# A change to a kernel

A Trainium2 kernel in raw Bass for eight cores. Each change is traced through the code before it is run; then its result is given, and at the end why.

## The inputs

From the reference program:

~~~python
kernel_name = 'mk_seq_preln_d1_jaxref_1024_10f608'
def setup_inputs(seed: int = 0):
    np.random.seed(seed)
    _w = jnp.asarray
    def _L0_attn_setup():
        import jax, jax.numpy as jnp
        import numpy as np
        DIM = 1024
        HEADS = 16
        DHEAD = 64
        INNER = HEADS * DHEAD
        B, N = (1, 2048)
        ROPE_BASE = 10000.0
        LN_EPS = 1e-05
        def rope_tables(seq_len, d, dtype):
            theta = 1.0 / ROPE_BASE ** (jnp.arange(0, d, 2, dtype=dtype) / d)
            pos = jnp.arange(seq_len, dtype=dtype)
            freqs = pos[:, None] * theta[None, :]
            emb = jnp.concatenate([freqs, freqs], axis=-1)
            return (jnp.cos(emb), jnp.sin(emb))
        def apply_rotary(x, cos, sin):
            x1, x2 = (x[..., ::2], x[..., 1::2])
            x_rot = jnp.stack([-x2, x1], axis=-1).reshape(x.shape)
            return x * cos + x_rot * sin
        key = jax.random.key(seed)
        ks = jax.random.split(key, 6)
        x = jax.random.normal(ks[0], (B, N, DIM), dtype=jnp.float32)
        gamma = jnp.ones((DIM,), dtype=jnp.float32)
        Wq = jax.random.normal(ks[1], (DIM, INNER), dtype=jnp.float32) * 0.02
        Wkv = jax.random.normal(ks[2], (DIM, 2 * INNER), dtype=jnp.float32) * 0.02
        W_bilinear = jnp.eye(DHEAD, dtype=jnp.float32)[None] + jax.random.normal(ks[3], (HEADS, DHEAD, DHEAD), dtype=jnp.float32) * 0.02
        Wo = jax.random.normal(ks[4], (INNER, DIM), dtype=jnp.float32) * 0.02
        return {'x': x, 'gamma': gamma, 'Wq': Wq, 'Wkv': Wkv, 'W_bilinear': W_bilinear, 'Wo': Wo}
    _L0_attn_in = _L0_attn_setup()
    def _L0_ffn_setup():
        import jax, jax.numpy as jnp
        import numpy as np
        B, S, D, H, E, K = (4, 1024, 1024, 2048, 8, 2)
        key = jax.random.key(seed)
        ks = jax.random.split(key, 5)
        s = 0.02
        return {'x': jax.random.normal(ks[0], (B, S, D), jnp.float32), 'W1': jax.random.normal(ks[1], (E, H, D), jnp.float32) * s, 'b1': jnp.zeros((E, H), jnp.float32), 'W2': jax.random.normal(ks[2], (E, D, H), jnp.float32) * s, 'b2': jnp.zeros((E, D), jnp.float32), 'Wg': jax.random.normal(ks[3], (E, D), jnp.float32) * s, 'bg': jnp.zeros((E,), jnp.float32)}
    _L0_ffn_in = _L0_ffn_setup()
    _d = {
        "L0_attn_x": _L0_attn_in["x"],
        "L0_attn_gamma": _L0_attn_in["gamma"],
        "L0_attn_Wq": _L0_attn_in["Wq"],
        "L0_attn_Wkv": _L0_attn_in["Wkv"],
        "L0_attn_W_bilinear": _L0_attn_in["W_bilinear"],
        "L0_attn_Wo": _L0_attn_in["Wo"],
        "L0_ffn_W1": _L0_ffn_in["W1"],
        "L0_ffn_b1": _L0_ffn_in["b1"],
        "L0_ffn_W2": _L0_ffn_in["W2"],
        "L0_ffn_b2": _L0_ffn_in["b2"],
        "L0_ffn_Wg": _L0_ffn_in["Wg"],
        "L0_ffn_bg": _L0_ffn_in["bg"],
    }
    _x0 = _d["L0_attn_x"]
    _d["L0_attn_x"] = jax.random.normal(jax.random.fold_in(jax.random.key(seed), 1), (4, 4096, 1024), dtype=_x0.dtype)
    del _x0
    return _d
~~~

## The kernel

This version passes the check below. Parts that the changes do not touch are left out, as marked.

~~~python
import itertools
import numpy as np
import ml_dtypes
from contextlib import ExitStack
import concourse.bass as bass
import concourse.mybir as mybir
from concourse.bass_utils import run_bass_kernel_spmd
F32 = mybir.dt.float32
BF16 = mybir.dt.bfloat16
U32 = mybir.dt.uint32
AF = mybir.ActivationFunctionType
ALU = mybir.AluOpType
AX = mybir.AxisListType
SEQ = 4096
OWN = 2048
D = 1024
# ... lines 17 to 19 left out
HID = 2048
NEXP = 8
EPS = 1e-5
SHIFT = 40.0
CAP = 640
NJ = CAP // 128
NY = 4
# ... lines 27 to 32 stand in the diff
SBUF_BYTES = 207 * 1024
class Arena:
    def __init__(self, nc, st):
        self.words = SBUF_BYTES // 4
        self.t = st.enter_context(nc.sbuf_tensor("arena", [128, self.words], F32))
        self.off = 0
        self.marks = []
    def _alloc(self, bytes_pp):
        off = (self.off + 63) // 64 * 64
        assert off + bytes_pp <= SBUF_BYTES, f"arena overflow: {off}+{bytes_pp}"
        self.off = off + bytes_pp
        return off
    def f32(self, cols, rows=128):
        off = self._alloc(cols * 4)
        return self.t[0:rows, off // 4: off // 4 + cols]
    def bf16(self, cols, rows=128):
        off = self._alloc(cols * 2 + (cols * 2) % 4)
        nw = (cols * 2 + 3) // 4
        return self.t[0:rows, off // 4: off // 4 + nw].bitcast(BF16)[:, 0:cols]
    def u32(self, cols):
        return self.f32(cols).bitcast(U32)
# ... lines 54 to 56 left out
        self.off = self.marks.pop()
# ... lines 58 to 64 left out
def build_nc():
# ... lines 66 to 76 left out
    b2 = dt("b2", [NEXP, D], F32, kind="ExternalInput").ap()
# ... lines 78 to 89 left out
    xbuf = dt("xbuf", [NEXP * OWN, XW // 2], F32).ap()
    aod = dt("aod", [7, 128, OWN], BF16).ap()
    w1h = dt("w1h", [NEXP, 128, 8 * HID], BF16).ap()
    w2h = dt("w2h", [NEXP, 128, 16 * D], BF16).ap()
    out = dt("out", [OWN + CAP, D], F32, kind="ExternalOutput").ap()
    with ExitStack() as st:
        S = Sems(nc, st)
        A = Arena(nc, st)
        PB = st.enter_context(nc.psum_tensor("PB", [128, 4096], F32))
        pb = [PB[:, i * 512:(i + 1) * 512] for i in range(8)]
# ... lines 100 to 102 left out
        c_ones128b = A.bf16(128)
# ... lines 104 to 109 left out
        c_iota = A.f32(40)
        c_tok = A.u32(16)
# ... lines 112 to 115 left out
        s_bias = A.f32(NPAIR)
        s_nm = A.f32(4)
        s_bv = A.f32(16, rows=1)
# ... lines 119 to 124 stand in the diff
        a_wk = A.bf16(D)
        a_wq = A.bf16(D)
        a_wv = A.bf16(2 * D)
        a_raw = [A.bf16(512) for _ in range(3)]
        a_t1 = [A.bf16(512) for _ in range(3)]
        a_sw = [A.bf16(512) for _ in range(3)]
        a_qr = [A.bf16(512) for _ in range(2)]
        a_sqk = [A.bf16(512) for _ in range(4)]
        a_sqq = [A.bf16(512) for _ in range(4)]
# ... lines 134 to 148 left out
        A.off = base + 135 * KB
        a_xnT = A.bf16(8 * SEQ).rearrange("p (d t) -> p d t", t=SEQ)
        A.off = base
# ... lines 152 to 155 left out
        A.off = base + 131 * KB
# ... lines 157 to 161 left out
        f_ms = A.bf16(128)
# ... lines 163 to 170 left out
        f_cnt = A.f32(2)
# ... lines 172 to 176 left out
        A.off = base + 135 * KB
        a_aoT = A.bf16(8 * OWN)
        xr_w = A.f32(16 * XW // 2)
        f_xr = xr_w.bitcast(BF16).rearrange("p (m f) -> p m f", f=XW)
        f_tail = xr_w.rearrange("p (m f) -> p m f", f=XW // 2)[:, :, D // 2:D // 2 + 4]
        assert A.off <= SBUF_BYTES, A.off
        A.off = base + 99 * KB
        f_w1 = [A.bf16(8 * HID), None]
        A.off = base + 49 * KB
        f_w2 = [A.bf16(16 * D), None]
# ... lines 187 to 192 stand in the diff
        assert A.off <= p_off + NP * 2048
        A.off = k1_off
        n_x += [A.f32(D) for _ in range(2)]
        A.off = v1_off
        n_x += [A.f32(D) for _ in range(4)]
        assert A.off <= v1_end
# ... lines 199 to 281 left out
        UNITS = len(unit_no)
# ... lines 283 to 289 left out
                evac[u] = "fe", n_fe
        def emptied(e, q, kind, i):
            sem, count = evac[unit_no[q, kind, i]]
# ... lines 293 to 299 stand in the diff
        def pieces_of(q):
            for kind, i in units_of(q) if q < 8 else units_of_end():
                for piece in range(pieces_in(kind, i)):
                    yield kind, i, piece, piece == pieces_in(kind, i) - 1
        def piece_count(q):
            return sum(1 for _ in pieces_of(q))
# ... lines 306 to 312 left out
        def piece_pe(e, q, kind, i, piece, last):
# ... lines 314 to 316 left out
            bank = pb[6 + u % 2]
# ... lines 318 to 333 left out
            elif kind == "v":
# ... lines 335 to 338 left out
                for d in (piece % 4 * 2, piece % 4 * 2 + 1):
                    for h in range(2):
                        tok = tile * 128 + h * 64
# ... lines 342 to 369 left out
            if last:
                r.then_inc(S["fu"], 1)
        def weights_dve(e, q):
            gam = c_gamma.unsqueeze(2).broadcast_to((128, 8, 128))
            for k, (w, name) in enumerate(((a_wq, "wq"), (a_wk, "wk"))):
                e.wait_ge(S[name], 16 * (q + 1))
                w3 = w.rearrange("p (d f) -> p d f", d=8)
                e.tensor_tensor(out=w3, in0=w3, in1=gam, op=ALU.mult).then_inc(S["wsc"], 1)
# ... lines 378 to 385 left out
        def unit_dve(e, q, kind, i):
# ... lines 387 to 393 left out
            bank = pb[6 + u % 2]
# ... lines 395 to 433 left out
        def turn_dve(e, q, kind, i, toks):
# ... lines 435 to 441 left out
            if kind == "r":
# ... lines 443 to 449 left out
                elif q:
                    e.wait_ge(S["fu"], unit_no[q - 1, "n", 1] + 1)
                e.tensor_tensor(out=a_sqk[i % 4], in0=a_kT[q % 2][:, toks],
                                in1=a_kT[q % 2][:, toks], op=ALU.mult).then_inc(S["sqk"], 1)
            else:
                if 4 * q + i >= 2:
                    pq, pi = (4 * q + i - 2) // 4, (4 * q + i - 2) % 4
                    e.wait_ge(S["fu"], unit_no[pq, "b", pi] + 1)
                e.tensor_tensor(out=a_qr[i % 2], in0=a_t1[n % 3], in1=a_sw[n % 3],
                                op=ALU.add).then_inc(S["qr"], 1)
        def swap_dma(e, q, kind, i):
# ... lines 461 to 468 left out
            even, odd, _ = swap_sems(n)
# ... lines 470 to 487 left out
        def end_piece_pe(e, kind, i, piece, bank):
            m, oh = i // 2, i % 2
            if kind == "o":
# ... lines 491 to 495 left out
                for h in range(2):
                    tok = piece * OWN + m * 128 + h * 64
# ... lines 498 to 501 left out
            if kind == "l":
                e.wait_ge(S["quo"], 29 + m // 4)
                for h in range(2):
                    tok = 7 * OWN + m * 128 + h * 64
# ... lines 506 to 526 left out
            po = bank[:, 0:32]
            e.matmul(po, c_tri, f_ms[:, g * 32:(g + 1) * 32], start=True, stop=False)
            for m in range(4 * g):
                e.matmul(by_tile(po), c_ones128b,
                         f_ms[:, m * 8:(m + 1) * 8].unsqueeze(1).broadcast_to((128, 4, 8)),
                         start=False, stop=False)
            for t in range(3):
                m = 4 * g + t
# ... lines 535 to 540 stand in the diff
                                 start=(m == 0), stop=(m == 15))
            return r
        def end_unit_dve(e, kind, i):
# ... lines 544 to 554 left out
            bank = pb[6 + u % 2]
            if kind == "o":
                m, oh = i // 2, i % 2
                half = r_x[m % NR][:, oh * 512:(oh + 1) * 512]
                if oh == 0:
                    e.wait_ge(S[f"rx{m % NR}"], 16 * (m // NR + 1))
                e.wait_ge(S["fu"], u + 1)
                e.tensor_tensor(out=half, in0=half, in1=bank, op=ALU.add).then_inc(S["fe"], 1)
            elif kind == "l":
                m, oh = i // 2, i % 2
                half = r_x[m % NR][:, oh * 512:(oh + 1) * 512]
                emptied(e, 8, "o", i)
                e.wait_ge(S["fu"], u + 1)
                e.tensor_tensor(out=half, in0=half, in1=bank, op=ALU.add).then_inc(S["fe"], 1)
# ... lines 569 to 571 left out
                e.bn_stats(f_st[m % 2][:, oh * 6:oh * 6 + 6], half).then_inc(S["lst"], 1)
# ... lines 573 to 578 left out
            elif kind == "g":
                sl = slice(i * 8, (i + 1) * 8)
                e.wait_ge(S["fu"], u + 1)
                e.tensor_tensor(out=f_lg[:, sl], in0=bank[:, 0:8], in1=c_bg,
                                op=ALU.add).then_inc(S["fe"], 1)
                emptied(e, 8, "g", i)
# ... lines 585 to 587 left out
                if i % 4 == 3:
                    choose_dve(e, i // 4)
            else:
# ... lines 591 to 599 stand in the diff
                                op=ALU.add).then_inc(S["fe"], 1)
# ... lines 601 to 607 stand in the diff
            v, half, z, s1, s2 = f_rt[0], f_rt[1], f_rt[2:6], f_rt[6], f_rt[7]
            done = 12 * c
            if k == 0:
# ... lines 611 to 613 left out
                e.tensor_scalar(out=v, in0=f_mv[c % 2][:, 1:8:2], scalar1=EPS, scalar2=None,
                                op0=ALU.add).then_inc(S["lrt"], 1)
                e.wait_ge(S["lrt"], done + 1)
                e.tensor_scalar(out=half.bitcast(U32), in0=v.bitcast(U32), scalar1=1,
                                scalar2=None, op0=ALU.logical_shift_right).then_inc(S["lrt"], 1)
                e.wait_ge(S["lrt"], done + 2)
                e.tensor_scalar(out=z[0].bitcast(U32), in0=half.bitcast(U32), scalar1=-1.0,
                                scalar2=GUESS, op0=ALU.mult, op1=ALU.add).then_inc(S["lrt"], 1)
# ... lines 622 to 624 left out
            e.wait_ge(S["lrt"], done)
            e.tensor_tensor(out=s1, in0=v, in1=z[k - 1], op=ALU.mult).then_inc(S["lrt"], 1)
            e.wait_ge(S["lrt"], done + 1)
            e.scalar_tensor_tensor(out=s2, in0=s1, scalar=-1.0, in1=z[k - 1], op0=ALU.mult,
                                   op1=ALU.mult).then_inc(S["lrt"], 1)
            e.wait_ge(S["lrt"], done + 2)
            e.scalar_tensor_tensor(out=z[k], in0=s2, scalar=3.0 * factor * factor, in1=z[k - 1],
                                   op0=ALU.add, op1=ALU.mult).then_inc(S["lrt"], 1)
        def apply_end_dve(e, m):
            e.wait_ge(S["lrt"], 12 * (m // 4) + 12)
            k = m % 4
            e.tensor_scalar(out=f_xr[:, m, 0:D], in0=r_x[m % NR],
                            scalar1=f_mv[m // 4 % 2][:, 2 * k:2 * k + 1],
                            scalar2=f_rt[5][:, k:k + 1], op0=ALU.subtract,
                            op1=ALU.mult).then_inc(S["lap"], 1)
        def choose_dve(e, g):
            m0, c0 = 4 * g, 32 * g
# ... lines 642 to 651 left out
            e.tensor_tensor(out=by_tile(f_m2[:, csl]), in0=it, in1=over8(f_e[:, 16 + m0:20 + m0]),
                            op=ALU.is_equal).then_inc(S["gm"], 1)
            e.wait_ge(S["gm"], g + 1)
            e.tensor_tensor(out=f_ms[:, csl], in0=f_m1[:, csl], in1=f_m2[:, csl],
                            op=ALU.add).then_inc(S["gms"], 1)
        def weigh_dve(e, g):
# ... lines 658 to 660 left out
            e.tensor_scalar(out=f_ex[:, m0:m0 + 4], in0=f_dl[:, m0:m0 + 4], scalar1=1.0,
                            scalar2=None, op0=ALU.add).then_inc(S["gw"], 1)
# ... lines 663 to 665 left out
            e.tensor_tensor(out=f_w[:, w2c], in0=f_w[:, w1c], in1=f_dl[:, m0:m0 + 4],
                            op=ALU.mult).then_inc(S["gw"], 1)
# ... lines 668 to 672 left out
        def place_dve(e, g):
            m0, csl = 4 * g, slice(32 * g, 32 * g + 32)
            emptied(e, 8, "p", g)
            for k, mk in enumerate((f_m1, f_m2)):
                n = g * 2 + k
                e.tensor_tensor(out=f_pr, in0=f_p2, in1=mk[:, csl], op=ALU.mult).then_inc(
                    S["gpr"], 1)
                e.wait_ge(S["gpr"], n + 1)
                e.tensor_reduce(f_df[:, 4 * k:4 * k + 4], by_tile(f_pr), axis=AX.X,
                                op=ALU.add).then_inc(S["gdf"], 1)
# ... lines 683 to 685 left out
        def turned_act(e, m):
            u = unit_no[8, "x", m]
            e.wait_ge(S["fu"], u + 1)
            if m >= 2:
                e.wait_ge(S["fu"], unit_no[8, "g", m - 2] + 1)
# ... lines 691 to 696 left out
        def shift_dve(e, q, u, bank):
            def v(k):
                return s_bv[0:1, k:k + 1]
            e.tensor_reduce(s_bv[0:1, 0:2], bank[0:1, 0:256].rearrange("p (k t) -> p k t", k=2),
                            axis=AX.X, op=ALU.max).then_inc(S["fe"], 1)
# ... lines 702 to 709 left out
            for k in range(2):
                y, done = v(4 + 3 * k), 10 * q + 3 + 3 * k
# ... lines 712 to 770 left out
        def first_values_pe(e, tile):
            j, half = tile // 2, tile % 2
# ... lines 773 to 1003 left out
        def attn_act(e):
# ... lines 1005 to 1007 left out
            for n in range(1024):
# ... lines 1009 to 1012 left out
                if n >= NP:
                    e.wait_ge(S["av"], n - NP + 1)
# ... lines 1015 to 1022 left out
            e.wait_ge(S["av"], 1024)
            e.wait_ge(S["ss"], 256)
            e.wait_ge(S["quo"], 31)
            e.activation(out=a_av, in_=pb[4], func=AF.Copy).then_inc(S["aex"], 1)
            e.wait_ge(S["cast"], 16 * 16 * NEXP)
            e.dma_start(out=f_w2[0], in_=w2h[0]).then_inc(S["wa2"], 16)
# ... lines 1029 to 1035 left out
        def divide_dve(e, c, k):
            p, qc = c // 4, c % 4
            if k == 0:
                e.wait_ge(S["av"], 32 * (c + 1))
                if c:
                    e.wait_ge(S["quo"], c)
                if c < 31:
                    e.tensor_copy(a_av, pb[4]).then_inc(S["aev"], 1)
                e.wait_ge(S["ss"], 8 * (c + 1))
                e.tensor_copy(a_rec[64:128, :], pb[5][0:64, :]).then_inc(S["sx"], 1)
                e.wait_ge(S["sx"], c + 1)
                e.tensor_tensor(out=a_rec[64:128, :], in0=a_rec[64:128, :], in1=pb[5][64:128, :],
                                op=ALU.add).then_inc(S["sev"], 1)
# ... lines 1049 to 1065 left out
            if c >= 27:
                dst = a_aoT[:, p * OWN + qc * 512:p * OWN + (qc + 1) * 512]
                if c == 27:
                    e.wait_ge(S["fu"], unit_no[7, "z", 0] + 1)
# ... lines 1070 to 1074 left out
            e.tensor_tensor(out=dst, in0=a_av, in1=a_rec, op=ALU.mult).then_inc(S["quo"], 1)
        def attn_dve(e):
            for p in range(NPAIR):
                if p < 7:
                    weights_dve(e, p + 1)
# ... lines 1080 to 1085 stand in the diff
                    c = n // 32 - 1
                    if off == 20:
                        values_weights_dve(e, p + 1)
                    if c >= 0 and n % 32 in divide_at(c):
                        divide_dve(e, c, divide_at(c).index(n % 32))
                    for kind, i, piece, last in steps[off]:
                        if last and p < 7:
                            unit_dve(e, p + 1, kind, i)
                        elif last:
                            end_unit_dve(e, kind, i)
            rest = [(kind, i) for kind, i, piece, last in left if last]
            early = [k for k, (kind, i) in enumerate(rest) if kind == "l" and i >= 24][0]
# ... lines 1098 to 1103 left out
        def attn_sp(e):
# ... lines 1105 to 1126 left out
            e.wait_ge(S["fu"], unit_no[7, "z", 0] + 1)
# ... lines 1128 to 1130 left out
            for m in range(16):
                if m == 4:
                    e.wait_ge(S["av"], 7 * 128)
                    e.wait_ge(S["cast"], 16 * 16 * NEXP)
                    e.dma_start(out=f_w1[0], in_=w1h[0]).then_inc(S["wa1"], 16)
                emptied(e, 8, "l", 2 * m + 1)
                e.dma_start(out=out[m * 128:(m + 1) * 128, :], in_=r_x[m % NR]).then_inc(
                    S[f"ow{m % NR}"], 16)
                if m + NR < 16:
                    e.wait_ge(S["lap"], m + 1)
# ... lines 1141 to 1146 stand in the diff
        def end_pool(e):
            e.wait_ge(S["fu"], unit_no[7, "n", 1] + 1)
            e.dma_start(out=r_wo, in_=wo[:]).then_inc(S["wo"], 16)
            e.wait_ge(S["fill"], 16 * NEXP)
            e.wait_ge(S["gtok"], 1)
            for g in range(4):
                e.wait_ge(S["lap"], 4 * (g + 1))
                e.wait_ge(S["gw"], 4 * (g + 1))
                e.wait_ge(S["gdu"], 2 * (g + 1))
# ... lines 1156 to 1167 stand in the diff
                attn_sp(e)
            def pool(e):
                e.dma_start(out=c_wbt, in_=wbt2[:]).then_inc(S["wbt"], 16)
# ... lines 1171 to 1174 left out
                for q in range(1, NPAIR):
                    weights_pool(e, q)
                    e.wait_ge(S["fu"], unit_no[q - 1, "n", 1] + 1)
# ... lines 1178 to 1194 left out
            blk.sync(sp)
            blk.gpsimd(pool)
            blk.scalar(act)
# ... lines 1198 to 1219 stand in the diff
        g_comb = A.f32(128)
        g_comb2 = A.f32(128)
        A.off = base + 135 * KB
        g_lnT = A.bf16(8 * OWN)
        g_hT = A.bf16(16 * 512)
        g_b2 = [A.f32(D) for _ in range(2)]
        g_t = A.f32(D)
# ... lines 1227 to 1245 stand in the diff
        def uses(b, n):
            return (n + NY - 1 - b) // NY
        def slots_pool(e, cap):
            for ex in range(NEXP):
                for j in range(NJ):
                    k = ex * NJ + j
                    e.wait_ge(S["yb"], k + 1)
                    if j == 0:
                        for b in range(NY):
                            e.wait_ge(S[f"ysc{b}"], 16 * uses(b, k))
                        if ex == 0:
                            stored(e)
                    rows = 128 if j < 4 else cap - 512
                    e.indirect_dma_start(
                        out=out[:], out_offset=bass.IndirectOffsetOnAxis(
                            ap=f_tok[ex % 2][0:rows, j:j + 1], axis=0),
                        in_=f_y[k % NY][0:rows, :], in_offset=None,
# ... lines 1263 to 1272 stand in the diff
            for d in range(8):
                r = e.transpose(pbV[k % 2][:, d * rows:(d + 1) * rows],
                                f_rowb[0:rows, j, d * 128:(d + 1) * 128],
                                c_ident[0:rows, 0:rows])
            r.then_inc(S["xtr"], 1)
        def turn_slots_act(e, ex, j, cap):
            k = ex * NJ + j
            rows = 128 if j < 4 else cap - 512
            e.wait_ge(S["xtr"], k + 1)
            if j == 0 and ex:
                e.wait_ge(S["hmm"], 32 * ex)
            e.activation(out=f_xT[:, 0:8 * cap].rearrange("p (d c) -> p d c", d=8)[
                :, :, j * 128:j * 128 + rows],
# ... lines 1286 to 1301 stand in the diff
                        if g == 0 and hf == 0 and ex:
                            e.wait_ge(S["ymm"], 2 * NJ * ex)
# ... lines 1304 to 1312 stand in the diff
                    e.dma_start(out=f_w1[ex % 2], in_=w1h[ex + 2]).then_inc(
# ... lines 1314 to 1390 stand in the diff
                    for oh in range(2):
                        k = t * 2 + oh
                        e.wait_ge(S["ymm"], k + 1)
                        src, at = pb[4 + k % 4][0:rows, :], slice(0, rows)
                        if rows == 64:
                            at = slice(oh * 64, (oh + 1) * 64)
                            src = pb[4 + k % 4][at, :]
# ... lines 1398 to 1410 stand in the diff
                    S["drs"], 16)
            e.wait_ge(S["gtr"], 16)
            for ex in range(NEXP):
                if ex >= 2:
                    e.wait_ge(S["dyev"], 32 * (ex - 1))
                e.dma_start(out=g_b2[ex % 2],
                            in_=b2[ex:ex + 1, :].broadcast_to((128, D))).then_inc(
                                S[f"db2{ex % 2}"], 16)
            for m in range(16):
                e.wait_ge(S["dyev"], 7 * 32 + 2 * (m + 1))
                e.dma_start(out=out[m * 128:(m + 1) * 128, :], in_=g_res[m]).then_inc(
# ... lines 1422 to 1428 stand in the diff
                e.wait_ge(S["dyev"], ex * 32)
                e.dma_start(out=f_w2[0], in_=w2t[ex]).then_inc(S["dw2"], 16)
        def dense_act(e):
            for ex in range(NEXP):
                for tc in range(4):
                    for hf in range(16):
                        n = (ex * 4 + tc) * 16 + hf
                        e.wait_ge(S["dhmm"], n + 1)
                        if hf == 0 and n:
                            e.wait_ge(S["dymm"], (ex * 4 + tc) * 8)
                        e.activation(out=g_hT[:, hf * 512:(hf + 1) * 512], in_=pb[hf % 4],
                                     func=AF.Relu,
                                     bias=c_b1[:, ex * 16 + hf:ex * 16 + hf + 1]).then_inc(
# ... lines 1442 to 1448 stand in the diff
                for d in range(8):
                    r = e.transpose(pbT[:, d * 128:(d + 1) * 128],
                                    f_xr[:, m, d * 128:(d + 1) * 128], c_ident)
                r.then_inc(S["gtr"], 1)
            for ex in range(NEXP):
                if ex:
                    e.wait_ge(S["dw1"], 16 * ex)
                else:
                    e.wait_ge(S["wa1"], 16)
                for tc in range(4):
# ... lines 1459 to 1474 left out
                    elif tc == 0:
                        e.wait_ge(S["wa2"], 16)
# ... lines 1477 to 1490 left out
        def dense_dve(e):
# ... lines 1492 to 1495 left out
            e.tensor_tensor(out=by_tile(g_comb2), in0=by_tile(f_m2), in1=w2b,
                            op=ALU.mult).then_inc(S["dc"], 1)
            e.wait_ge(S["dc"], 1)
            e.tensor_tensor(out=g_comb, in0=g_comb, in1=g_comb2, op=ALU.add).then_inc(S["dc"], 1)
# ... lines 1500 to 1505 left out
            for ex in range(NEXP):
                for m in range(16):
                    for oh in range(2):
# ... lines 1509 to 1516 left out
                        e.tensor_tensor(out=g_t[:, oh * 512:(oh + 1) * 512],
                                        in0=g_b2[ex % 2][:, oh * 512:(oh + 1) * 512],
                                        in1=pb[4 + (m * 2 + oh) % 4],
                                        op=ALU.add).then_inc(S["dyb"], 1)
                        e.wait_ge(S["dyb"], k + 1)
                        e.scalar_tensor_tensor(
# ... lines 1523 to 1526 left out
                            op0=ALU.mult, op1=ALU.add).then_inc(S["dyev"], 1)
# ... lines 1528 to 1607 left out
def make_in_maps(L0_attn_x, L0_attn_gamma, L0_attn_Wq, L0_attn_Wkv, L0_attn_W_bilinear,
                 L0_attn_Wo, L0_ffn_W1, L0_ffn_b1, L0_ffn_W2, L0_ffn_b2, L0_ffn_Wg,
                 L0_ffn_bg):
    C = np.ascontiguousarray
    x = np.asarray(L0_attn_x, dtype=np.float32)
    consts = _host_constants()
    A = np.asarray(L0_attn_W_bilinear, np.float32).transpose(0, 2, 1)
    wb_half = C(A.transpose(1, 0, 2).reshape(64, H * DH))
    wbt2 = np.concatenate([wb_half, wb_half], axis=0)
    shared = dict(
# ... lines 1618 to 1631 left out
        b2=C(np.asarray(L0_ffn_b2, np.float32)),
# ... lines 1633 to 1664 left out
~~~

## The check

Each version is built for the chip and then run in the instruction-level simulator with its race detector on. The run must end, and the outputs must be finite and agree with the reference within bounds. A version can fail by a data race, a semaphore race, a deadlock, NaN or inf, wrong values, a read of memory that it has not written, or a refusal by the build. The simulator fills memory that was never written with NaN and refuses most reads of bytes that still belong to an earlier tile.

## Change 1, to the kernel above

~~~diff
--- before.py
+++ after.py
@@ -27,6 +27,7 @@
 XW = D + 8
 NP = 11
 VT = 256
+EARLY = 256
 NR = 6
 KB = 1024
 GUESS = 1593424000.0
@@ -119,6 +120,8 @@
         n_st = [A.f32(12) for _ in range(4)]
         n_mv = [A.f32(4) for _ in range(4)]
         n_rs = [A.f32(6) for _ in range(4)]
+        f_pad = A.f32(8)
+        f_tot = A.f32(8)
         base = A.off = (A.off + 63) // 64 * 64
         a_cos = A.bf16(SEQ)
         a_sin = A.bf16(SEQ)
@@ -187,6 +190,22 @@
         A.off = base + 135 * KB
         f_w1[1] = A.bf16(8 * HID)
         f_w2[1] = A.bf16(16 * D)
+        A.off = base
+        f_xT = A.bf16(8 * CAP)
+        f_hT = A.bf16(16 * CAP)
+        f_y = [A.f32(D) for _ in range(NY)]
+        f_b2 = [[None, None], [None, A.f32(512)]]
+        assert A.off <= base + 49 * KB
+        A.off = base + 81 * KB
+        f_rows = A.f32(NJ * XW // 2)
+        f_rowb = f_rows.bitcast(BF16).rearrange("p (j f) -> p j f", f=XW)
+        f_rowt = f_rows.rearrange("p (j f) -> p j f", f=XW // 2)[:, :, D // 2:D // 2 + 4]
+        f_b2[0] = [A.f32(512) for _ in range(2)]
+        f_b2[1][0] = A.f32(512)
+        f_tok = [A.u32(NJ) for _ in range(2)]
+        f_wsel = [A.f32(NJ) for _ in range(2)]
+        f_wtmp = A.f32(NJ)
+        assert A.off <= base + 99 * KB
         A.off = p_off
         n_xn = [A.bf16(D) for _ in range(4)]
         n_x = [A.f32(D) for _ in range(3)]
@@ -293,7 +312,7 @@
             e.wait_ge(S[sem], count)
         FILLED = [off for off in range(6, 126) if off % 32 not in (1, 2)]
         WORK = {"b": 2.0, "n": 2.0, "t": 2.5, "z": 1.5, "w": 1.0, "r": 0.5, "s": 0.5}
-        FILLED_END = [off for off in range(21, 128) if off % 32 not in (1, 2, 3)]
+        FILLED_END = [off for off in range(20, 128) if off % 32 not in (1, 2, 3)]
         COST = {"o": 1.0, "l": 1.0, "x": 0.7, "g": 0.4, "w": 1.0, "p": 2.0, "e": 0.2, "a": 0.2}
         def pieces_in(kind, i):
             return {"k": 8, "q": 8, "v": 8, "o": 7, "x": 4, "g": 4, "w": i}.get(kind, 1)
@@ -535,6 +554,10 @@
                 r = e.matmul(by_tile(bank[:, (t + 1) * 8:32]), c_ones128b,
                              f_ms[:, m * 8:(m + 1) * 8].unsqueeze(1).broadcast_to(
                                  (128, 3 - t, 8)), start=False, stop=(t == 2))
+            if g == 2:
+                for m in range(12):
+                    r = e.matmul(bank[:, 32:40], c_ones128b, f_ms[:, m * 8:(m + 1) * 8],
+                                 start=(m == 0), stop=(m == 11))
             if g == 3:
                 for m in range(16):
                     r = e.matmul(bank[:, 32:40], c_ones128b, f_ms[:, m * 8:(m + 1) * 8],
@@ -591,9 +614,18 @@
                 if i == 3:
                     weigh_dve(e, i)
                 e.wait_ge(S["fu"], u + 1)
+                if i == 2:
+                    e.wait_ge(S["gz"], 1)
+                    e.tensor_scalar(out=f_tot[:, 0:1], in0=bank[:, 32:33], scalar1=-1.0,
+                                    scalar2=float(EARLY), op0=ALU.mult,
+                                    op1=ALU.add).then_inc(S["gpx"], 1)
+                    e.wait_ge(S["gpx"], 1)
+                    e.tensor_scalar(out=f_pad[:, 0:1], in0=f_tot[:, 0:1], scalar1=0.0,
+                                    scalar2=None, op0=ALU.max).then_inc(S["gpad"], 1)
                 if i == 3:
-                    e.tensor_reduce(f_cnt[:, 0:1], bank[:, 32:40], axis=AX.X,
-                                    op=ALU.max).then_inc(S["gcn"], 1)
+                    e.wait_ge(S["gio"], 1)
+                    e.tensor_tensor(out=f_tot, in0=bank[:, 32:40], in1=f_pad,
+                                    op=ALU.add).then_inc(S["gtt"], 1)
                 if i:
                     e.wait_ge(S["gpr"], 2 * i)
                 e.tensor_tensor(out=f_p2, in0=bank[:, 0:32], in1=c_iota[:, 8:40],
@@ -601,7 +633,16 @@
                 place_dve(e, i)
                 if i < 3:
                     weigh_dve(e, i)
-                else:
+                if i == 2:
+                    e.wait_ge(S["gpad"], 1)
+                    emptied(e, 8, "p", 2)
+                    e.tensor_scalar(out=c_iota[:, 8:40:8], in0=c_iota[:, 8:40:8],
+                                    scalar1=f_pad[:, 0:1], scalar2=None,
+                                    op0=ALU.add).then_inc(S["gio"], 1)
+                if i == 3:
+                    e.wait_ge(S["gtt"], 1)
+                    e.tensor_reduce(f_cnt[:, 0:1], f_tot, axis=AX.X,
+                                    op=ALU.max).then_inc(S["gcn"], 1)
                     e.wait_ge(S["gcn"], 1)
                     e.tensor_copy(f_flag, f_cnt[:, 0:1]).then_inc(S["flag"], 1)
         def root_end_dve(e, c, k):
@@ -1080,6 +1121,7 @@
                 else:
                     e.wait_ge(S["fu"], unit_no[7, "z", 0] + 1)
                     e.tensor_copy(f_tail[:, :, 0].bitcast(U32), c_tok).then_inc(S["gtok"], 1)
+                    e.memset(f_pad, 0.0).then_inc(S["gz"], 1)
                 steps, left = filling(p)
                 for off in range(128):
                     n = p * 128 + off
@@ -1141,6 +1183,20 @@
                     e.wait_ge(S[f"ow{m % NR}"], 16 * (m // NR + 1))
                     e.dma_start(out=r_x[m % NR], in_=x_roll[(m + NR) * 128:(m + NR + 1) * 128, :]
                                 ).then_inc(S[f"rx{m % NR}"], 16)
+            for k in range(2):
+                e.wait_ge(S[f"sc{k}"], 16 * 12)
+            e.wait_ge(S["av"], 1024)
+            e.dma_start(out=f_rows.rearrange("p (j f) -> p j f", f=XW // 2)[:, 0:EARLY // 128, :],
+                        in_=xbuf[0:EARLY, :].rearrange("(j p) f -> p j f", p=128)).then_inc(
+                            S["rowa"], 16)
+            for oh in range(2):
+                e.dma_start(out=f_b2[0][oh],
+                            in_=b2[0:1, oh * 512:(oh + 1) * 512].broadcast_to((128, 512))
+                            ).then_inc(S["b20"], 16)
+        def scattered(e):
+            for k in range(2):
+                e.wait_ge(S[f"sc{k}"], 16 * 12)
+            e.wait_ge(S["scl"], 16 * 8)
         def stored(e):
             for b in range(NR):
                 e.wait_ge(S[f"ow{b}"], 16 * ((16 + NR - 1 - b) // NR))
@@ -1156,12 +1212,12 @@
                 for m in range(4 * g, 4 * g + 4):
                     for k in range(2):
                         if g < 3 and m:
-                            e.wait_ge(S["sc"], 16 * (2 * m + k))
+                            e.wait_ge(S[f"sc{k}"], 16 * m)
                         e.indirect_dma_start(
                             out=xbuf[:], out_offset=bass.IndirectOffsetOnAxis(
                                 ap=f_du[k][:, m:m + 1], axis=0),
                             in_=xr_w[:, m * XW // 2:(m + 1) * XW // 2],
-                            in_offset=None).then_inc(S["sc"], 16)
+                            in_offset=None).then_inc(S[f"sc{k}" if g < 3 else "scl"], 16)
         with nc.Block("attn") as blk:
             def sp(e):
                 begin_sp(e)
@@ -1198,22 +1254,6 @@
             blk.tensor(pe)
             blk.vector(dve)
         A.off = base
-        f_xT = A.bf16(8 * CAP)
-        f_hT = A.bf16(16 * CAP)
-        f_y = [A.f32(D) for _ in range(NY)]
-        f_b2 = [[None, None], [None, A.f32(512)]]
-        assert A.off <= base + 49 * KB
-        A.off = base + 81 * KB
-        f_rows = A.f32(NJ * XW // 2)
-        f_rowb = f_rows.bitcast(BF16).rearrange("p (j f) -> p j f", f=XW)
-        f_rowt = f_rows.rearrange("p (j f) -> p j f", f=XW // 2)[:, :, D // 2:D // 2 + 4]
-        f_b2[0] = [A.f32(512) for _ in range(2)]
-        f_b2[1][0] = A.f32(512)
-        f_tok = [A.u32(NJ) for _ in range(2)]
-        f_wsel = [A.f32(NJ) for _ in range(2)]
-        f_wtmp = A.f32(NJ)
-        assert A.off <= base + 99 * KB
-        A.off = base
         g_res = [A.f32(D) for _ in range(12)]
         A.off = base + 81 * KB
         g_res += [A.f32(D) for _ in range(4)]
@@ -1227,19 +1267,21 @@
         assert A.off <= SBUF_BYTES, A.off
         def slots_sp(e, cap):
             part = cap - 512
-            e.wait_ge(S["sc"], 16 * 32)
+            scattered(e)
             for ex in range(NEXP):
                 if ex:
                     e.wait_ge(S["xtr"], NJ * ex)
-                    e.wait_ge(S["wsel"], ex)
-                e.dma_start(out=f_rows.rearrange("p (j f) -> p j f", f=XW // 2)[:, 0:4, :],
-                            in_=xbuf[ex * OWN:ex * OWN + 512, :].rearrange(
-                                "(j p) f -> p j f", p=128)).then_inc(S["rows"], 16)
+                    e.wait_ge(S["wsel"], ex + 1)
+                first = 0 if ex else EARLY
+                e.dma_start(out=f_rows.rearrange("p (j f) -> p j f", f=XW // 2)[
+                    :, first // 128:4, :],
+                    in_=xbuf[ex * OWN + first:ex * OWN + 512, :].rearrange(
+                        "(j p) f -> p j f", p=128)).then_inc(S["rows"], 16)
                 e.dma_start(out=f_rows.rearrange("p (j f) -> p j f", f=XW // 2)[0:part, 4, :],
                             in_=xbuf[ex * OWN + 512:ex * OWN + cap, :]).then_inc(S["rows"], 16)
                 if ex >= 2:
                     e.wait_ge(S["ya"], 2 * NJ * (ex - 1))
-                for oh in range(2):
+                for oh in range(2 if ex else 0):
                     e.dma_start(out=f_b2[ex % 2][oh],
                                 in_=b2[ex:ex + 1, oh * 512:(oh + 1) * 512].broadcast_to(
                                     (128, 512))).then_inc(S[f"b2{ex % 2}"], 16)
@@ -1263,10 +1305,17 @@
                         compute_op=ALU.add).then_inc(S[f"ysc{k % NY}"], 16)
             for b in range(NY):
                 e.wait_ge(S[f"ysc{b}"], 16 * uses(b, NEXP * NJ))
+        def group(ex, g, cap):
+            first = cap // 2 if ex else EARLY
+            return (first, cap - first) if g else (0, first)
         def turn_slots_pe(e, ex, j, cap):
             k = ex * NJ + j
             rows = 128 if j < 4 else cap - 512
-            if j == 0:
+            if k == 0:
+                e.wait_ge(S["rowa"], 16)
+            elif k == EARLY // 128:
+                e.wait_ge(S["rows"], 32)
+            elif j == 0:
                 e.wait_ge(S["rows"], 32 * (ex + 1))
             if k >= 2:
                 e.wait_ge(S["xev"], k - 1)
@@ -1286,16 +1335,19 @@
                 in_=pbV[k % 2][:, 0:8 * rows].rearrange("p (d c) -> p d c", d=8),
                 func=AF.Copy).then_inc(S["xev"], 1)
         def slots_act(e, cap):
-            half = cap // 2
             stored(e)
-            for j in range(NJ):
+            for j in range(EARLY // 128):
                 turn_slots_act(e, 0, j, cap)
-            e.wait_ge(S["fu"], UNITS)
-            e.wait_ge(S["sc"], 16 * 32)
-            e.dma_start(out=f_w1[1], in_=w1h[1]).then_inc(S["wb1"], 16)
-            e.dma_start(out=f_w2[1], in_=w2h[1]).then_inc(S["wb2"], 16)
             for ex in range(NEXP):
                 for g in range(2):
+                    c0, width = group(ex, g, cap)
+                    if ex == 0 and g == 1:
+                        for j in range(EARLY // 128, NJ):
+                            turn_slots_act(e, 0, j, cap)
+                        e.wait_ge(S["fu"], UNITS)
+                        scattered(e)
+                        e.dma_start(out=f_w1[1], in_=w1h[1]).then_inc(S["wb1"], 16)
+                        e.dma_start(out=f_w2[1], in_=w2h[1]).then_inc(S["wb2"], 16)
                     for hf in range(16):
                         n = (ex * 2 + g) * 16 + hf
                         e.wait_ge(S["hmm"], n + 1)
@@ -1304,9 +1356,9 @@
                             if ex + 1 < NEXP:
                                 e.dma_start(out=f_w2[(ex + 1) % 2], in_=w2h[ex + 1]).then_inc(
                                     S["wb2" if ex % 2 == 0 else "wa2"], 16)
-                        c = hf * cap + g * half
-                        e.activation(out=f_hT[:, c:c + half],
-                                     in_=pb[n % 4][:, 0:half], func=AF.Relu,
+                        c = hf * cap + c0
+                        e.activation(out=f_hT[:, c:c + width],
+                                     in_=pb[n % 4][:, 0:width], func=AF.Relu,
                                      bias=c_b1[:, ex * 16 + hf:ex * 16 + hf + 1]).then_inc(
                                          S["h"], 1)
                 if ex + 2 < NEXP:
@@ -1314,77 +1366,102 @@
                         S["wa1" if ex % 2 == 0 else "wb1"], 16)
                 for j in range(NJ if ex + 1 < NEXP else 0):
                     turn_slots_act(e, ex + 1, j, cap)
+        def first_layer_pe(e, ex, g, cap):
+            c0, width = group(ex, g, cap)
+            for hf in range(16):
+                n = (ex * 2 + g) * 16 + hf
+                if n >= 4:
+                    e.wait_ge(S["h"], n - 3)
+                for d in range(8):
+                    r = e.matmul(
+                        pb[n % 4][:, 0:width],
+                        f_w1[ex % 2][:, d * HID + hf * 128:d * HID + (hf + 1) * 128],
+                        f_xT[:, d * cap + c0:d * cap + c0 + width],
+                        start=(d == 0), stop=(d == 7))
+                r.then_inc(S["hmm"], 1)
+        def second_layer_pe(e, ex, j, cap):
+            done = (j + 1) * 128 <= group(ex, 0, cap)[1]
+            e.wait_ge(S["h"], ex * 32 + (16 if done else 32))
+            if j == 4 and cap == 576:
+                k = (ex * NJ + j) * 2
+                e.wait_ge(S["ya"], k - 2)
+                for hf in range(16):
+                    for oh in range(2):
+                        r = e.matmul(
+                            pb[4 + (k + oh) % 4][oh * 64:(oh + 1) * 64, :],
+                            f_hT[:, hf * cap + 512:(hf + 1) * cap],
+                            f_w2[ex % 2][:, hf * D + oh * 512:hf * D + (oh + 1) * 512],
+                            start=(hf == 0), stop=(hf == 15))
+                r.then_inc(S["ymm"], 2)
+                return
+            for oh in range(2):
+                k = (ex * NJ + j) * 2 + oh
+                if k >= 4:
+                    e.wait_ge(S["ya"], k - 3)
+                for hf in range(16):
+                    r = e.matmul(
+                        pb[4 + k % 4],
+                        f_hT[:, hf * cap + j * 128:hf * cap + (j + 1) * 128],
+                        f_w2[ex % 2][:, hf * D + oh * 512:hf * D + (oh + 1) * 512],
+                        start=(hf == 0), stop=(hf == 15))
+                r.then_inc(S["ymm"], 1)
         def slots_pe(e, cap):
-            half = cap // 2
+            early = EARLY // 128
             emptied(e, 8, "p", 3)
-            for j in range(NJ):
+            for j in range(early):
+                turn_slots_pe(e, 0, j, cap)
+            e.wait_ge(S["wa1"], 16)
+            e.wait_ge(S["xev"], early)
+            first_layer_pe(e, 0, 0, cap)
+            e.wait_ge(S["wa2"], 16)
+            for j in range(early):
+                second_layer_pe(e, 0, j, cap)
+            for j in range(early, NJ):
                 turn_slots_pe(e, 0, j, cap)
             for ex in range(NEXP):
                 wsem = "wb" if ex % 2 else "wa"
                 e.wait_ge(S[wsem + "1"], 16 * (ex // 2 + 1))
                 e.wait_ge(S["xev"], NJ * (ex + 1))
-                for g in range(2):
-                    for hf in range(16):
-                        n = (ex * 2 + g) * 16 + hf
-                        if n >= 4:
-                            e.wait_ge(S["h"], n - 3)
-                        for d in range(8):
-                            r = e.matmul(
-                                pb[n % 4][:, 0:half],
-                                f_w1[ex % 2][:, d * HID + hf * 128:d * HID + (hf + 1) * 128],
-                                f_xT[:, d * cap + g * half:d * cap + (g + 1) * half],
-                                start=(d == 0), stop=(d == 7))
-                        r.then_inc(S["hmm"], 1)
+                for g in range(2) if ex else (1,):
+                    first_layer_pe(e, ex, g, cap)
                 e.wait_ge(S[wsem + "2"], 16 * (ex // 2 + 1))
-                for j in range(NJ):
-                    e.wait_ge(S["h"], ex * 32 + (16 if (j + 1) * 128 <= half else 32))
-                    if j == 4 and cap == 576:
-                        k = (ex * NJ + j) * 2
-                        e.wait_ge(S["ya"], k - 2)
-                        for hf in range(16):
-                            for oh in range(2):
-                                r = e.matmul(
-                                    pb[4 + (k + oh) % 4][oh * 64:(oh + 1) * 64, :],
-                                    f_hT[:, hf * cap + 512:(hf + 1) * cap],
-                                    f_w2[ex % 2][:, hf * D + oh * 512:hf * D + (oh + 1) * 512],
-                                    start=(hf == 0), stop=(hf == 15))
-                        r.then_inc(S["ymm"], 2)
-                        continue
-                    for oh in range(2):
-                        k = (ex * NJ + j) * 2 + oh
-                        if k >= 4:
-                            e.wait_ge(S["ya"], k - 3)
-                        for hf in range(16):
-                            r = e.matmul(
-                                pb[4 + k % 4],
-                                f_hT[:, hf * cap + j * 128:hf * cap + (j + 1) * 128],
-                                f_w2[ex % 2][:, hf * D + oh * 512:hf * D + (oh + 1) * 512],
-                                start=(hf == 0), stop=(hf == 15))
-                        r.then_inc(S["ymm"], 1)
+                for j in range(0 if ex else early, NJ):
+                    second_layer_pe(e, ex, j, cap)
                     if ex + 1 < NEXP:
-                        if j == 1:
-                            e.wait_ge(S["h"], ex * 32 + 32)
-                            turn_slots_pe(e, ex + 1, 0, cap)
-                        elif j in (2, 3):
-                            turn_slots_pe(e, ex + 1, 2 * j - 3, cap)
-                            turn_slots_pe(e, ex + 1, 2 * j - 2, cap)
+                        e.wait_ge(S["h"], ex * 32 + 32)
+                        if ex:
+                            turns = {1: (0,), 2: (1, 2), 3: (3, 4)}.get(j, ())
+                        else:
+                            turns = {2: (0, 1), 3: (2, 3, 4)}.get(j, ())
+                        for i in turns:
+                            turn_slots_pe(e, ex + 1, i, cap)
+        def tails(e, ex, j0, j1, n):
+            e.tensor_copy(f_tok[ex % 2][:, j0:j1], f_rowt[:, j0:j1, 0].bitcast(U32)).then_inc(
+                S["tok"], 1)
+            e.scalar_tensor_tensor(out=f_wtmp[:, j0:j1], in0=f_rowt[:, j0:j1, 1],
+                                   scalar=float(ex), in1=f_rowt[:, j0:j1, 2], op0=ALU.is_equal,
+                                   op1=ALU.mult).then_inc(S["wt"], 1)
+            e.wait_ge(S["wt"], n)
+            e.tensor_tensor(out=f_wsel[ex % 2][:, j0:j1], in0=f_wtmp[:, j0:j1],
+                            in1=f_rowt[:, j0:j1, 3], op=ALU.add).then_inc(S["wsel"], 1)
         def slots_dve(e, cap):
             stored(e)
             for ex in range(NEXP):
-                e.wait_ge(S["rows"], 32 * (ex + 1))
-                if ex >= 2:
-                    for b in range(NY):
-                        e.wait_ge(S[f"ysc{b}"], 16 * uses(b, NJ * (ex - 1)))
-                e.tensor_copy(f_tok[ex % 2], f_rowt[:, :, 0].bitcast(U32)).then_inc(S["tok"], 1)
-                e.scalar_tensor_tensor(out=f_wtmp, in0=f_rowt[:, :, 1], scalar=float(ex),
-                                       in1=f_rowt[:, :, 2], op0=ALU.is_equal,
-                                       op1=ALU.mult).then_inc(S["wt"], 1)
-                e.wait_ge(S["wt"], ex + 1)
-                e.tensor_tensor(out=f_wsel[ex % 2], in0=f_wtmp, in1=f_rowt[:, :, 3],
-                                op=ALU.add).then_inc(S["wsel"], 1)
+                if ex == 0:
+                    e.wait_ge(S["rowa"], 16)
+                    tails(e, 0, 0, EARLY // 128, 1)
+                else:
+                    e.wait_ge(S["rows"], 32 * (ex + 1))
+                    if ex >= 2:
+                        for b in range(NY):
+                            e.wait_ge(S[f"ysc{b}"], 16 * uses(b, NJ * (ex - 1)))
+                    tails(e, ex, 0, NJ, ex + 2)
                 e.wait_ge(S[f"b2{ex % 2}"], 32 * (ex // 2 + 1))
                 for j in range(NJ):
                     t = ex * NJ + j
+                    if t == EARLY // 128:
+                        e.wait_ge(S["rows"], 32)
+                        tails(e, 0, t, NJ, 2)
                     if t >= NY:
                         e.wait_ge(S[f"ysc{t % NY}"], 16 * (t // NY))
                     rows = 128 if j < 4 else cap - 512
@@ -1398,13 +1475,15 @@
                         e.tensor_tensor(out=f_y[t % NY][0:rows, oh * 512:(oh + 1) * 512],
                                         in0=f_b2[ex % 2][oh][at, :],
                                         in1=src, op=ALU.add).then_inc(S["ya"], 1)
-                    e.wait_ge(S["wsel"], ex + 1)
+                    e.wait_ge(S["wsel"], 1 if t < EARLY // 128 else ex + 2)
                     e.wait_ge(S["ya"], 2 * t + 2)
                     e.tensor_scalar(out=f_y[t % NY][0:rows, :], in0=f_y[t % NY][0:rows, :],
                                     scalar1=f_wsel[ex % 2][0:rows, j:j + 1], scalar2=None,
                                     op0=ALU.mult).then_inc(S["yb"], 1)
         def dense_sp(e):
             stored(e)
+            e.wait_ge(S["rowa"], 16)
+            e.wait_ge(S["b20"], 32)
             e.wait_ge(S["fu"], UNITS)
             for m in range(16):
                 e.dma_start(out=g_res[m], in_=out[m * 128:(m + 1) * 128, :]).then_inc(
@@ -1422,7 +1501,7 @@
                     S["dout"], 16)
             e.wait_ge(S["dout"], 16 * 16)
         def dense_pool(e):
-            e.wait_ge(S["sc"], 16 * 32)
+            scattered(e)
             for ex in range(1, NEXP):
                 e.wait_ge(S["dh"], ex * 64)
                 e.dma_start(out=f_w1[0], in_=w1t[ex]).then_inc(S["dw1"], 16)
@@ -1442,7 +1521,7 @@
                                          S["dh"], 1)
         def dense_pe(e):
             emptied(e, 8, "p", 3)
-            e.wait_ge(S["sc"], 16 * 32)
+            scattered(e)
             for m in range(16):
                 if m:
                     e.wait_ge(S["dlev"], m)
~~~

### Trace

1. The diff, in order.
   - `EARLY = 256`; `f_pad` and `f_tot` (8 f32 each) go in front of `base`.
   - The expert-phase layout (`f_xT`, `f_hT`, `f_y`, `f_b2`, `f_rows`, `f_tok`, `f_wsel`) moves earlier in the source.
   - `FILLED_END` starts at 20 instead of 21.
   - Unit "p" 2 gains 12 matmuls into `bank[:, 32:40]`. DVE derives a pad from them (gz, gpx, gpad), adds it to `c_iota[:, 8:40:8]` (gio) and forms `f_tot` (gtt, gcn).
   - SP loads `f_rows[:, 0:2]` and `f_b2[0]` inside the attention block (rowa, b20).
   - Scatter semaphore `sc` splits into `sc0`, `sc1`, `scl`.
   - The slots routines run expert 0 in groups of 256 and cap-256. `tails` splits, so wt and wsel counts shift. `dense_sp` waits for rowa and b20.

2. Space. Two 32-byte tiles at 64-byte alignment move `base` by at most 128 bytes. The largest end printed is `base + 135 KB + 32 KB + 33024` bytes, 199.25 KB above base, against 207 KB. That leaves 7.75 KB for the constants, whose declarations are partly left out. No total can be formed, and the growth is small.

3. The extra matmuls, g=2. `start=(m == 0)` clears the bank's written bits after the `po` group has stopped. The Trainium skill's PSUM page says bits are cleared and data stays, so columns 0:32 remain readable. The operands `f_ms` for m=0..11 are the groups that the `po` matmuls of g=0..2 already use. `r` becomes the last matmul and carries fu; matmuls finish in program order.

4. The pad on DVE. `f_pad` is zeroed with gz; i=2 waits gz 1, writes `f_tot[:,0:1] = 256 - cnt`, waits gpx 1, writes `f_pad[:,0:1] = max(.,0)` with gpad. The bank read is finished before `f_p2` raises fe, so PE cannot refill the bank under it. Only one PSUM input is used in each instruction. Legal.

5. Does changing `c_iota` disturb group 2? Its `f_p2` reads `c_iota[:, 8:40]` and raises fe; the change waits gpad 1 and `emptied(e, 8, "p", 2)`. Columns 8, 16, 24, 32 are expert 0 in each of four tiles. Group 3 waits gio 1 before `f_tot` and `f_p2`. Closed. `f_tot` is rewritten at i=3 after its earlier reader, since gio follows gpad. The maximum waits gtt, and the flag copy waits gcn. The pad is included in the capacity test.

6. Can group 3 write into rows 0..255 of expert 0? If 12 tiles gave 384 tokens, the pad is 0 and the next position is 384; if they gave 200, the pad is 56 and it is 256. Never below 256. Unfilled rows keep the prefill, which Pool waits for with `fill`. The values read early are therefore final.

7. Scatter semaphores. `sc0` and `sc1` each receive m=0..11, total 192. At tile m Pool waits `16 * m`: m=1 waits 16, m=11 waits 176, all earlier increments of that semaphore, so no partial count can satisfy it. `scl` gets 8 scatters and is only waited for at 128. Closed against the DMA page's warning on shared semaphores.

8. Is the early load a race with the `scl` scatters? SP waits `sc{k}` 192 and reads `xbuf[0:EARLY]`, while scatters with `out=xbuf[:]` may be flying. Step 6 makes the bytes disjoint. A detector that charged each indirect DMA with its whole target would flag this; the printed lines do not settle that. The passing code let eight scatters into `xbuf[:]` overlap, which hints at real addresses, though all come from one queue.

9. What occupied base+81..99 KB when `f_rows` and `f_b2[0]` arrive? Lines 134 to 148 are left out. SP waits av 1024, so every AV matmul is done. The sc waits imply lap 12, whose tiles 8..11 need quo 31. Not implied are the last ss count and divide 31. `f_w2[0]` at 49..81 KB waits ss 256 as well, and the new load does not. Whether probability tiles or divide scratch lie in 81..99 KB cannot be seen; this stays a risk, not a finding.

10. SP in slots. ex=0: `scattered`, then tiles 2:4 and tile 4, rows 32. ex=1 waits xtr 5 and wsel 2; ex=2 waits wsel 3. wsel gets two increments in expert 0, then one each, so ex+1 is exact. `b20` is 32 from the early pair, then 64 for expert 2, matching `32 * (ex // 2 + 1)`.

11. DVE in slots. `tails` counts for wt: 1, 2, then ex+2 = 3 for expert 1 and 9 for expert 7. The weight wait is 1 for t=0,1, then ex+2: 2 for the rest of expert 0, 3 for expert 1. Exact. `f_tok` columns 2:5 are written before tiles 2..4 raise yb, so Pool reads written indices.

12. PE and ACT in expert 0. PE turns j=0,1, waits xev 2, runs 16 units of width 256, then second-layer j=0,1 after h 16. That wait means banks 0..3 are drained before turns 2..4 reuse `pbV`; line 100 to 102 hides its banks, but the old turns relied on the same drained state. Turn k=2 waits rows 32 and xev 1. ACT follows the same order: two turns, h 1..16, three turns, then g=1. PE waits xev 5 before n=16. Widths 320 or 384 fit one bank.

13. Deadlock check at the crossover. After j=2 PE waits h 32, then turns expert 1, needing rows 64; SP needs wsel 2; DVE supplies it at t=2 after ya 4 and rows 32. None depends on the later turns. The final j=4 with cap 576 waits ya 6 (k=8), supplied by tiles 0..2. For ex>=1 the h wait now comes after j=0, and ACT can reach it without PE's later work.

14. Weight loads. ACT starts `f_w1[1]` over `xr_w` after `scattered(e)` and fu UNITS. `f_w1[0]` is reloaded after all 32 hmm of expert 0. Ordered.

15. Dense branch. `g_res` at base+81 KB overlays `f_rows` and `f_b2[0]`; `dense_sp` waits rowa 16 and b20 32 first. Pool and PE wait for all scatters. Closed.

16. `FILLED_END` from 20 shifts filler pieces slightly; the filler routine is left out, so a wait cycle from it cannot be shown or excluded.

17. Forecast: the traced counts and orders agree. The riskiest new access is the early `xbuf[0:EARLY]` read into reused SBUF, closed for data by the pad through `S["gio"]` and guarded for space by `e.wait_ge(S["av"], 1024)`. A pass is expected; a data race is the likeliest alternative.

Verdict before the run: it passes the check (chance of passing: 73 in 100).

### Result

The version passed the check. It also gave the right result on a Trainium2 chip.

## Why change 1 passed

A near version failed with a semaphore race:

~~~text
SemaphoreRace: Pool (I-946) waits for semaphore $140 s_sc >= 16, which can be met by Pool (I-943) (incremented it to 16) and also by Pool (I-945) (incremented it to 32): on hardware the wait may pass after either.
~~~

From that version to this one:

~~~diff
--- before.py
+++ after.py
@@ -1184,5 +1184,6 @@
                     e.dma_start(out=r_x[m % NR], in_=x_roll[(m + NR) * 128:(m + NR + 1) * 128, :]
                                 ).then_inc(S[f"rx{m % NR}"], 16)
-            e.wait_ge(S["sc"], 16 * 24)
+            for k in range(2):
+                e.wait_ge(S[f"sc{k}"], 16 * 12)
             e.wait_ge(S["av"], 1024)
             e.dma_start(out=f_rows.rearrange("p (j f) -> p j f", f=XW // 2)[:, 0:EARLY // 128, :],
@@ -1194,6 +1195,7 @@
                             ).then_inc(S["b20"], 16)
         def scattered(e):
-            e.wait_ge(S["sc"], 16 * 24)
-            e.wait_ge(S["sc3"], 16 * 8)
+            for k in range(2):
+                e.wait_ge(S[f"sc{k}"], 16 * 12)
+            e.wait_ge(S["scl"], 16 * 8)
         def stored(e):
             for b in range(NR):
@@ -1210,11 +1212,11 @@
                 for m in range(4 * g, 4 * g + 4):
                     for k in range(2):
-                        if g < 3 and 2 * m + k >= 2:
-                            e.wait_ge(S["sc"], 16 * (2 * m + k - 1))
+                        if g < 3 and m:
+                            e.wait_ge(S[f"sc{k}"], 16 * m)
                         e.indirect_dma_start(
                             out=xbuf[:], out_offset=bass.IndirectOffsetOnAxis(
                                 ap=f_du[k][:, m:m + 1], axis=0),
                             in_=xr_w[:, m * XW // 2:(m + 1) * XW // 2],
-                            in_offset=None).then_inc(S["sc" if g < 3 else "sc3"], 16)
+                            in_offset=None).then_inc(S[f"sc{k}" if g < 3 else "scl"], 16)
         with nc.Block("attn") as blk:
             def sp(e):
~~~

The easiest place to break was the scatter counting in `end_pool`. In the near version one semaphore `sc` served both `k` streams. Its first two scatters, `m=0` with `k=0` and `k=1`, go out with no `sc` wait. At `m=1`, `k=0` the guard `2 * m + k >= 2` holds and the wait is `16 * (2 * m + k - 1)` = 16, with both scatters possibly in flight. The message says this: I-946's wait for `s_sc >= 16` can be met by I-943 or by I-945. Only the wait at `m=1`, `k=0` asks for 16, and the increments to 16 and to 32 are those of the two `m=0` scatters.

The hazard is in the message and also on the skill's DMA page: when two DMAs in flight share a semaphore, a later one's completions can fill the count. So two DMAs in flight must not share a semaphore on which a wait asks for less than all their increments, unless the increments it does not count are ordered after the wait or after the ones it counts.

Here `S[f"sc{k}"]` with `e.wait_ge(S[f"sc{k}"], 16 * m)` leaves at most one scatter in flight per semaphore. For `m=1` the wait is 16 and for `m=11` it is 176, each the sum of all increments issued so far on that semaphore. Scatters of `g == 3` use `scl`, which `scattered` waits for only at its full total.

The early read keeps its bytes apart because `f_pad` pushes expert 0's group-3 positions to 256 or beyond.

The trace in hindsight. The forecast was right. Step 7 decided it: each of `sc0` and `sc1` ends at 192, the waits run from 16 to 176 and cover every earlier increment, and `scl` totals 128.

Two steps are false. Step 14 says "ACT starts `f_w1[1]` over `xr_w`". `f_w1[1]` fills base+135 to 167 KB, where `a_aoT` lay; `f_w2[1]` fills 167 to 199 KB and overlays `xr_w`. The waits named, `scattered(e)` and `fu` UNITS, precede both loads, so the conclusion stands. Step 9 says "Not implied are the last ss count and divide 31". SP reaches the new load only after its loop has passed `emptied(e, 8, "l", 2 * m + 1)` for `m=15`; PE starts that unit after `e.wait_ge(S["quo"], 29 + m // 4)`, which is 32, and divide 31 itself waits ss 256, so both are implied.

The pass settles for the simulator the doubts of step 8 (the detector's view of `xbuf[:]`), step 9 (what lay in 81 to 99 KB) and step 16 (filler). Steps 2, 9, 12 and 16 rested partly on left-out lines; step 8 on a guess.

To carry over. When DMA completions counted on one semaphore may overlap, check that every increment a wait on it does not count is ordered after the wait or after the increments it counts; otherwise give each transfer in flight its own semaphore, as `sc0` and `sc1` do here.
